# A change to a kernel

A Trainium2 kernel in raw Bass. Each change is traced through the code before it is run; then its result is given, and at the end why.

## The inputs

From the reference program:

~~~python
kernel_name = 'mk_gnn_preln_d2_gnn_r8_7b52c6'
~~~

The reference program's inputs, by name, type and shape:

~~~text
x: float32 [6250, 128]
src: int32 [100000]
dst: int32 [100000]
edge_attr_128: float32 [100000, 128]
L0_gnn_W1_nbr: float32 [128, 128]
L0_gnn_W1_root: float32 [128, 128]
L0_gnn_b1: float32 [128]
L0_gnn_W2_nbr: float32 [128, 128]
L0_gnn_W2_root: float32 [128, 128]
L0_gnn_b2: float32 [128]
L1_gnn_W: float32 [256, 384]
L1_gnn_b: float32 [256]
L1_gnn_gamma: float32 [256]
L1_gnn_beta: float32 [256]
~~~

## The kernel

This version passes the check below. Parts that the changes do not touch are left out, as marked.

~~~python
import concourse.bass as bass
from concourse import mybir
from contextlib import ExitStack
def build_gnn(nc, x, src_cols, dst_cols, src_rows, dst_rows, edge_t, w1n, w1r, w2n, w2r, b1, b2,
              wab, wc, lb, gamma_beta, out, edges):
    F32, BF16, I32, I16 = mybir.dt.float32, mybir.dt.bfloat16, mybir.dt.int32, mybir.dt.int16
    ALU = mybir.AluOpType
    ACT = mybir.ActivationFunctionType
    AX = mybir.AxisListType
    ds = bass.ds
    P = 128
    NP, F = x.shape
    NT = NP // P
    NB = 7
    NI = NT // NB
    GT = 4
    GE = GT * P
    NG = edge_t.shape[0]
    TILES = NG * GT
    E = edges
    SL = 4
    ITER = NG // SL
    H2 = 2 * F
# ... lines 24 to 33 stand in the diff
        def sb(name, shape, dt=F32):
            return ctx.enter_context(nc.sbuf_tensor(name, shape, dt))
        def dram(name, shape, dt=F32):
            return nc.dram_tensor(name, shape, dt).ap()
        def sem(name):
            return ctx.enter_context(nc.semaphore(name))
        h_tab = [dram("h0_tab", (NP, F)), dram("h1_tab", (NP, F))]
        p_tab = dram("p_tab", (NP, H2))
        z_tab = dram("z_tab", (NG, P, 2 * GE))
# ... lines 43 to 46 left out
        X = sb("X", [P, NT, F])
        H = sb("H", [P, NT, F])
        Q = sb("Q", [P, 3, NT, H2], BF16)
# ... lines 50 to 55 left out
        WAB = sb("WAB", [P, 2 * H2])
        WC = sb("WC", [P, H2])
        B1, B2 = sb("B1", [P, F]), sb("B2", [P, F])
        LB = sb("LB", [P, 2])
        GB = sb("GB", [P, 4])
        iota_i = sb("iota_i", [P, F], I32)
        iota = sb("iota", [P, F])
        upper = sb("upper", [P, F])
# ... lines 64 to 66 left out
        wneg = sb("wneg", [P, NT])
        wpos = sb("wpos", [P, NT])
        words = sb("words", [1, NG], I32)
        words2 = sb("words2", [1, NG], I32)
        inv_deg = sb("inv_deg", [P, NT])
        ones = sb("ones", [P, P])
        ones_bf = sb("ones_bf", [P, P], BF16)
        bn = sb("bn", [P, 24])
        ARENA = 11776
        arena = sb("arena", [P, ARENA])
        q_space = Q[:].rearrange("p a b c -> p (a b c)").bitcast(F32)
        def carve(space, at, *shape, dt=F32):
            n = 1
            for d in shape:
                n *= d
            w = n if dt in (F32, I32) else n // 2
            assert at + w <= space.shape[1], (at, w)
            v = space[:, at:at + w]
            if dt != F32:
                v = v.bitcast(dt)
            if len(shape) == 2:
                v = v.rearrange("p (a b) -> p a b", a=shape[0])
            elif len(shape) == 3:
                v = v.rearrange("p (a b c) -> p a b c", a=shape[0], b=shape[1])
            return v, at + w
        AGG, _ = carve(arena, 0, NT, F + 1)
# ... lines 93 to 107 left out
        group_at, a = carve(q_space, a, NG)
        rows, a = carve(q_space, a, SL * GT, F)
        onehot, a = carve(q_space, a, 2, GE)
        hs, a = carve(q_space, a, F)
        hst, a = carve(q_space, a, F)
        winhot, a = carve(q_space, a, WT, NT, dt=BF16)
        ranked, a = carve(q_space, a, WT * NT)
        rank, a = carve(q_space, a, WT)
        hist, a = carve(q_space, a, TILES)
# ... lines 117 to 135 stand in the diff
            return PS[:, ds(bank, 1), cols].rearrange("p a f -> p (a f)")
        def banks(n):
            return PS[:, n:n + 2, :].rearrange("p a b -> p (a b)")[:, 0:NB * F]
        def bc(ap, n):
            return ap.unsqueeze(2).to_broadcast([ap.shape[0], ap.shape[1], n])
        def rep(ap, n):
# ... lines 142 to 147 stand in the diff
            k.source, k.h_ready, k.stored = sem(f"{name}_source"), sem(f"{name}_h_ready"), sem(f"{name}_stored")
        def norm_sems(k, name):
            k.centred, k.squared = sem(f"{name}_centred"), sem(f"{name}_squared")
            k.squares_used = sem(f"{name}_squares_used")
            k.var, k.root = sem(f"{name}_var"), sem(f"{name}_root")
        in_idx, in_x, in_w = sem("in_idx"), ring("in_x", NI), sem("in_w")
# ... lines 154 to 166 left out
        for c in range(2):
            k = Sems()
            k.onehot_ready, k.sum_ready = sem(f"conv{c}_onehot_ready"), sem(f"conv{c}_sum_ready")
            k.sum_added = sem(f"conv{c}_sum_added")
# ... lines 171 to 184 left out
        pq.turned, pq.evicted, pq.product = sem("pq_turned"), sem("pq_evicted"), sem("pq_product")
        pq.p_ready, pq.p_stored = sem("pq_p_ready"), ring("pq_p_stored", 2)
        pq.part, pq.rest = ring("pq_part", 3), ring("pq_rest", 2)
        srt = Sems()
        srt.win_ready, srt.winhot_ready = sem("sort_win_ready"), sem("sort_winhot_ready")
        srt.hist_ready, srt.hist_taken = sem("sort_hist_ready"), sem("sort_hist_taken")
        srt.total_ready, srt.hist_turned = sem("sort_total_ready"), sem("sort_hist_turned")
        srt.hist_t_ready, srt.base_summed, srt.base_ready = (
            sem("sort_hist_t_ready"), sem("sort_base_summed"), sem("sort_base_ready"))
        srt.base_stored, srt.base_in = sem("sort_base_stored"), sem("sort_base_in")
        srt.passed_ready, srt.words_summed = sem("sort_passed_ready"), sem("sort_words_summed")
        srt.words_ready = sem("sort_words_ready")
        srt.ranked, srt.pos_ready = sem("sort_ranked"), sem("sort_pos_ready")
        p1 = Sems()
        p1.oht_ready, p1.oht_used, p1.z_ready = sem("pass1_oht_ready"), sem("pass1_oht_used"), sem("pass1_z_ready")
        p1.done, p1.stats_done = sem("pass1_done"), sem("pass1_stats_done")
        p1.edges_landed, p1.z_stored = ring("pass1_edges_landed", SL), ring("pass1_z_stored", SL)
        norm = Sems()
# ... lines 203 to 215 stand in the diff
        def stepper(eng, s, base=0):
            n = [0]
            def step(ins):
                n[0] += 1
                ins.then_inc(s, 1)
                eng.wait_ge(s, base + n[0])
            step.n = n
            return step
        def windows(eng, g, words=words):
            word = nc.values_load(words[0:1, ds(g, 1)], engines=(eng.engine,), min_val=0,
                                  max_val=64 * (NT - 1) + NT - 1,
                                  skip_runtime_bounds_check_because="src and dst lie in the padded nodes")
            return eng.snap(word // 64), eng.snap(word % 64 + 1)
        def window(w):
            return nc.s_assert_within(w, 0, NT - 1,
                                      skip_runtime_bounds_check_because="src and dst lie in the padded nodes")
        def tick(eng, reg):
            eng.reg_add(reg, reg, 1)
            return eng.snap(reg, min_val=1, max_val=NG * NT)
        def in_turn(eng, lag, body):
            lead = max(1, -(-lag // SL))
            for i in range(lead):
                for s in range(SL):
                    body(i, s)
            with eng.Fori(lead, ITER) as i:
                for s in range(SL):
# ... lines 242 to 247 stand in the diff
            if isinstance(i, int) and not 0 <= i < ITER:
                return None
            return i, s
        def rows_of(tab, i):
            return tab[ds(i * (NB * P), NB * P), :].rearrange("(j p) f -> p j f", p=P)
        def sorted_rows(g):
            return m_tab[ds(g * GE, GE), :].rearrange("(t p) f -> p t f", p=P)
        def columns(tab, g):
            return tab[:, ds(g * GT, GT)]
# ... lines 257 to 280 left out
        def _(sp):
# ... lines 282 to 316 left out
            def load_edges(g, s):
                sp.dma_start(ebuf[:, s, :], square(edge_t, g)).then_inc(p1.edges_landed[s], 16)
                sp.dma_start(d16[:, s, :], row16(dst16_tab, g)).then_inc(p1.edges_landed[s], 16)
# ... lines 320 to 323 left out
            def edges_in_z_out(i, s):
                g = i * SL + s
                if not (isinstance(i, int) and i == ITER - 1):
                    sp.wait_ge(p1.done, g + SL + 1)
                    load_edges(g + SL, s)
                sp.wait_ge(p1.z_ready, g + SL + 1)
                sp.dma_start(square(z_tab, g), zb[:, s, :]).then_inc(p1.z_stored[s], 16)
            with sp.Fori(0, ITER - 1) as i:
                for s in range(SL):
                    edges_in_z_out(i, s)
            for s in range(SL):
                edges_in_z_out(ITER - 1, s)
# ... lines 336 to 355 stand in the diff
                             ).then_inc(fin.out[i % 3], 16)
            all_stored(sp, fin.out)
        @block.gpsimd
        def _(pool):
            nc.gpsimd.iota(iota_i[:], pattern=[[1, F]], base=0, channel_multiplier=0).then_inc(iota_done, 1)
            nc.gpsimd.iota(win_i[:, 0, :], pattern=[[-P, NT]], base=0, channel_multiplier=0).then_inc(iota_done, 1)
            nc.gpsimd.iota(win_i[:, 1, :], pattern=[[P, NT]], base=0, channel_multiplier=1).then_inc(iota_done, 1)
            nc.gpsimd.iota(group_at_i, pattern=[[GE, NG]], base=0, channel_multiplier=0).then_inc(iota_done, 1)
            nc.gpsimd.memset(ones[:], 1.0)
            nc.gpsimd.memset(ones_bf[:], 1.0)
            nc.gpsimd.memset(AGG, 0.0).then_inc(agg_zeroed, 1)
            def gather_all(n, table, buf, width, freed, before):
                for g in range(NG):
                    s = g % SL
                    if g >= SL:
                        pool.wait_ge(freed, before + g - SL + 1)
                        pool.sem_inc(wait_done, 1)
# ... lines 373 to 379 left out
            gather_all(0, h_tab[0], rows, F, conv[0].group_done, 0)
            pool.wait_ge(node[0].h_ready, NI)
            nc.gpsimd.memset(AGG, 0.0).then_inc(agg_zeroed, 1)
            pool.wait_ge(node[0].stored, 16 * NI)
            gather_all(1, h_tab[1], rows, F, conv[1].group_done, 0)
            all_stored(pool, pq.p_stored)
            gather_all(2, p_tab, prow, H2, p1.done, SL)
            pool.wait_ge(p1.done, NG + SL)
# ... lines 388 to 394 stand in the diff
                    nc.gpsimd.indirect_dma_start(m_tab, bass.IndirectOffsetOnAxis(pos_i[:, t:t + 1], 0),
                                                 mrow[:, s, k, :], None).then_inc(ms.scattered[s], 16)
                if g == 0:
                    pool.wait_ge(p1.stats_done, NG)
                    for q in range(SL):
                        pool.wait_ge(p1.z_stored[q], 16 * ITER)
                    nc.gpsimd.memset(MSUM.rearrange("p a b -> p (a b)"), 0.0).then_inc(sg.sums_zeroed, 1)
        @block.scalar
        def _(act):
            def squares(k):
                for i in range(NI):
                    act.wait_ge(k.centred, i + 1)
                    if i >= 2:
                        act.wait_ge(k.squares_used, i - 1)
# ... lines 409 to 412 left out
            for c in range(2):
# ... lines 414 to 419 left out
                if c == 0:
                    act.sem_inc(srt.hist_taken, 1)
                with act.Fori(0, ITER) as i:
                    act.wait_ge(n.root_turned, i + 1)
                    act.sem_inc(wait_done, 1)
# ... lines 425 to 463 left out
            def evict(i, s):
                g = i * SL + s
                act.wait_ge(p1.done, g + SL + 1)
                if not (isinstance(i, int) and i == 0):
                    act.wait_ge(p1.z_stored[s], i * 16)
                    act.wait_ge(p1.stats_done, g - SL + 1)
                for h in range(2):
                    ins = nc.scalar.activation(zb[:, s, h * GE:(h + 1) * GE], PS[:, 2 * s + h, :], ACT.Identity,
                                               bias=LB[:, h:h + 1])
                ins.then_inc(p1.z_ready, 1)
            all_stored(act, pq.p_stored)
            act.wait_ge(pq.part[2], CH)
            act.sem_inc(p1.z_ready, SL)
# ... lines 477 to 511 stand in the diff
            step = stepper(dve, chain)
            dve.wait_ge(iota_done, 4)
            step(v.tensor_copy(iota[:], iota_i[:]))
            step(v.tensor_copy(wneg[:], win_i[:, 0, :]))
            step(v.tensor_copy(wpos[:], win_i[:, 1, :]))
            step(v.tensor_scalar(ident[:], iota[:], wpos[:, 0:1], None, ALU.is_equal))
            step(v.tensor_copy(group_at, group_at_i))
            step(v.tensor_scalar(upper[:], iota[:], wpos[:, 0:1], None, ALU.is_gt))
            v.tensor_copy(upper_bf[:], upper[:]).then_inc(consts, 1)
# ... lines 521 to 528 left out
            def layer_norm(k, out_ready):
                step(v.tensor_scalar(stat[:, 1, :], stat[:, 0, :], -1.0 / F, None, ALU.mult))
                for i in range(NI + 1):
                    if i < NI:
                        t = slice(i * NB, (i + 1) * NB)
                        v.tensor_tensor(H[:, t, :], X[:, t, :], bc(stat[:, 1, t], F), ALU.add).then_inc(k.centred, 1)
# ... lines 535 to 560 left out
            def add_sums(k, n, w):
# ... lines 562 to 565 left out
                v.tensor_tensor(a, a, pair_sums((n + 1) % 2, cols), ALU.add).then_inc(k.sum_added, 1)
            def sum_by_window(k, g, pair, before):
                lo, hi = windows(dve, g)
                with dve.Fori(lo, hi) as w:
                    n, w = tick(dve, pair), window(w)
                    v.scalar_tensor_tensor(onehot[:, ds(n % 2, 1), :].rearrange("p a (t b) -> p (a t) b", b=P),
                                           bc(dst_f[:, ds(g * GT, GT)], P), wneg[:, ds(w, 1)],
                                           rep(iota[:], GT), ALU.add, ALU.is_equal).then_inc(k.onehot_ready, 1)
# ... lines 574 to 578 left out
            def place_by_rank(i):
                dve.wait_ge(srt.ranked, i + 1)
                at = dve.snap(i * 3)
                v.tensor_tensor(ranked.rearrange("p (h b) -> p h b", h=2), PS[:, 4:6, 0:WT * NT // 2],
                                winhot.rearrange("p (h a) b -> p h (a b)", h=2), ALU.mult).then_inc(srt_step, 1)
                dve.wait_ge(srt_step, at + 1)
                v.tensor_reduce(rank, ranked.rearrange("p (a b) -> p a b", b=NT), AX.X, ALU.add).then_inc(srt_step, 1)
                dve.wait_ge(srt_step, at + 2)
                v.tensor_copy(pos_i[:, ds(i * WT, WT)], rank).then_inc(srt_step, 1)
                dve.wait_ge(srt_step, at + 3)
# ... lines 589 to 608 stand in the diff
            dve.wait_ge(words_in, 16)
            dve.wait_ge(floats_ready, 1)
            step(v.tensor_scalar(pos_i[:], src_i[:], 7, None, ALU.logical_shift_right))
            v.tensor_copy(src_win, pos_i[:]).then_inc(srt.win_ready, 1)
            dve.wait_ge(srt.win_ready, 1)
            for c in range(2):
                k, n = conv[c], node[c]
                dve.wait_ge(agg_zeroed, c + 1)
                dve.sem_inc(k.sum_added, 1)
                pair, before = dve.alloc_register(f"dve_pair{c}"), dve.alloc_register(f"dve_before{c}")
                dve.reg_mov(pair, 0)
                dve.reg_mov(before, 0)
                v.memset(PS[:, 0, 0:F + 1], 0.0).then_inc(k.sum_ready, 1)
# ... lines 622 to 673 left out
            def onehot_by_window(i, s, pair):
                lo, hi = windows(dve, i * SL + s)
# ... lines 676 to 681 left out
            def count_z(g, s, valid=GE):
                dve.wait_ge(p1.z_ready, g + SL + 1)
                for h in range(2):
                    ins = v.bn_stats(stats[:, h, ds(g, 1), :].rearrange("p a b -> p (a b)"),
                                     zb[:, s, h * GE:h * GE + valid])
                ins.then_inc(p1.stats_done, 1)
            dve.wait_ge(pq.part[2], CH)
            all_stored(dve, pq.p_stored)
            pair = dve.alloc_register("dve_pair2")
            dve.reg_mov(pair, 0)
            def pass1(i, s):
                if back(i, s, 0):
                    onehot_by_window(i, s, pair)
                at = back(i, s, 1)
# ... lines 696 to 698 left out
                if s == SL - 1 and not (isinstance(i, int) and i == ITER):
                    x = X[:, ds(i, 1), :].rearrange("p a f -> p (a f)")
                    v.tensor_tensor(x, x, H[:, ds(i, 1), :].rearrange("p a f -> p (a f)"), ALU.add)
            in_turn(dve, 1, pass1)
            dve.wait_ge(p1.stats_done, NG)
            nst = stepper(dve, norm.step)
            for h in range(2):
                nst(v.bn_aggr(bn[:, 2 * h:2 * h + 2], stats[:, h].rearrange("p a b -> p (a b)")))
            mv = bn[:, 0:4].rearrange("p (h k) -> p k h", k=2)
            v.tensor_scalar(bn[:, 4:6], mv[:, 1, :], EPS, None, ALU.add).then_inc(norm.var, 1)
            dve.wait_ge(norm.root, 1)
# ... lines 710 to 773 stand in the diff
                    dve.wait_ge(fin.out[i % 3], 16 * (i // 3))
                v.tensor_tensor(outs[:, i % 3, :], banks(4 + i % 2 * 2), node_tiles(X, i), ALU.add
                                ).then_inc(fin.added, 1)
        @block.tensor
        def _(pe):
            mm, turn = nc.tensor.matmul, nc.tensor.transpose
# ... lines 780 to 785 left out
            for c in range(2):
                k, n = conv[c], node[c]
                pair = pe.alloc_register(f"pe_pair{c}")
                pe.reg_mov(pair, 0)
                wn, wr, b = (W1N, W1R, B1) if c == 0 else (W2N, W2R, B2)
                pe.sem_inc(n.root_turned, 1)
                if c == 1:
                    pe.wait_ge(srt.total_ready, 1)
# ... lines 794 to 811 stand in the diff
                       ).then_inc(srt.words_summed, 1)
                with pe.Fori(0, ITER) as i:
                    for s in range(SL):
                        lo, hi = windows(pe, i * SL + s)
                        pe.wait_ge(rows_landed[s], i * (16 * GT) + 16 * GT * (c * ITER + 1))
                        with pe.Fori(lo, hi):
                            m = tick(pe, pair)
                            pe.wait_ge(k.onehot_ready, m)
                            pe.wait_ge(k.sum_added, m)
                            hot = onehot[:, ds(m % 2, 1), :].rearrange("p a e -> p (a e)")
                            for t in range(GT):
                                ins = mm(pair_sums(m % 2, slice(0, F)), rows[:, s * GT + t, :],
                                         hot[:, t * P:(t + 1) * P], start=t == 0, stop=t == GT - 1,
                                         skip_group_check=True)
                            high = hot.bitcast(BF16).rearrange("p (e k) -> p e k", k=2)
                            for t in range(GT if c == 0 else 0):
                                ins = mm(pair_sums(m % 2, slice(F, F + 1)),
                                         high[:, t * P:(t + 1) * P, 1:2].rearrange("p e k -> p (e k)"),
                                         ones_bf[:, 0:1], start=t == 0, stop=t == GT - 1, skip_group_check=True)
                            ins.then_inc(k.sum_ready, 1)
                        mm(PS[:, 7, 0:1], ones_bf[:], ones_bf[:, 0:1], start=True, stop=True).then_inc(k.group_done, 1)
                        if s == 1:
                            pe.wait_ge(srt.winhot_ready, i + (1 + c * ITER))
                            if c == 0:
                                for t in range(WT):
                                    ins = mm(PS[0:NT, 5, t:t + 1], winhot[:, t, :], ones_bf[:, 0:1],
                                             start=True, stop=True)
                                ins.then_inc(srt.hist_ready, 1)
                            else:
                                pe.wait_ge(srt.base_in, i * 16 + 16)
                                for h in range(2):
# ... lines 843 to 845 left out
                                    ins = mm(PS[:, 4 + h, 0:cols], ones[0:1, :], brow[0:1, h * cols:(h + 1) * cols],
# ... lines 847 to 851 left out
                        elif s == 2:
                            pe.wait_ge(n.root_lhs, i + 1)
                            mm(PS[:, 3, 0:F], hst, wr[:], start=True, stop=False)
                            ins = mm(PS[:, 3, 0:F], ones[0:1, :], b[0:1, :], start=False, stop=c == 0)
# ... lines 856 to 871 left out
            def turn_h(i):
# ... lines 873 to 875 left out
                for j in range(NB):
                    ins = turn(place(0, j), H[:, i * NB + j, :], ident[:])
                ins.then_inc(pq.turned, 1)
            turn_h(0)
            for c in range(CH):
# ... lines 881 to 886 left out
                for j in range(j0, j1):
                    bank = PS[:, 2 + 3 * (c % 2) + j - j0, :]
                    ins = mm(bank, ht[:, i % 2, j * F:(j + 1) * F], WAB[:], start=True, stop=True)
# ... lines 890 to 893 left out
            pair = pe.alloc_register("pe_pair2")
            pe.reg_mov(pair, 0)
            with pe.Fori(0, ITER) as i:
                for s in range(SL):
                    g = i * SL + s
                    lo, hi = windows(pe, g)
                    pe.wait_ge(p1.edges_landed[s], i * 32 + 32)
                    pe.wait_ge(p1.z_ready, g + 1)
                    for h in range(2):
                        mm(PS[:, 2 * s + h, :], WC[:, h * F:(h + 1) * F], ebuf[:, s, :], start=True, stop=False,
                           skip_group_check=True)
                    with pe.Fori(lo, hi) as w:
                        m, w = tick(pe, pair), window(w)
                        pe.wait_ge(p1.oht_ready, m)
                        hot = oht[:, ds(m % 2, 1), :].rearrange("p a e -> p (a e)")
                        for h in range(2):
                            for j in range(3):
                                part = Q[:, j, ds(w, 1), h * F:(h + 1) * F].rearrange("p a b -> p (a b)")
                                ins = mm(PS[:, 2 * s + h, :], part, hot, start=False, stop=False,
                                         skip_group_check=True)
                        ins.then_inc(p1.oht_used, 1)
                    pe.wait_ge(rows_landed[s], i * (16 * GT) + 16 * GT * (2 * ITER + 1))
                    for t in range(GT):
                        for h in range(2):
                            ins = mm(PS[:, 2 * s + h, t * P:(t + 1) * P],
# ... lines 919 to 949 stand in the diff
                    pe.wait_ge(fin.added, i - 1)
                for j in range(NB):
                    ins = turn(place(4 + i % 2 * 2, j), MSUM[:, i * NB + j, :], ident[:])
                ins.then_inc(fin.turned, 1)
def kernel(x, src, dst, edge_attr_128, L0_gnn_W1_nbr, L0_gnn_W1_root, L0_gnn_b1, L0_gnn_W2_nbr,
# ... lines 955 to 959 left out
    P, GE = 128, 512
    N, F = x.shape
    E = src.shape[0]
    NP = -(-N // P) * P
    NG = -(-E // GE)
# ... lines 965 to 970 left out
    sp, dp = padded(src, EP, N), padded(dst, EP, N)
# ... lines 972 to 991 left out
~~~

## The check

Each version is built for the chip and then run in the instruction-level simulator with its race detector on. The run must end, and the outputs must be finite and agree with the reference within bounds. A version can fail by a data race, a semaphore race, a deadlock, NaN or inf, wrong values, a read of memory that it has not written, or a refusal by the build. The simulator fills memory that was never written with NaN and refuses most reads of bytes that still belong to an earlier tile. The race detector takes semaphore waits and drains, with what follows from them, as order. Queue order serves between TensorE's matmuls and transposes, except in the row-tile case below; on another engine it does not order a compute instruction's write after an earlier compute instruction's read, whatever the distance. It also counts as data races, when nothing orders them, two engines on one PSUM bank and 32-partition quadrant, reads included; two matmuls from different row tiles of one tiling mode into one bank and quadrant; and two Pool instructions in which different Q7 cores both read or both write the same 16 partitions, the cores being counted from each operand's start partition. A wait on an engine's compute instruction covers its earlier compute instructions. Most reads of SBUF or PSUM bytes last written under another tensor's name are refused, padding included.

## Change 1, to the kernel above

~~~diff
--- before.py
+++ after.py
@@ -24,10 +24,24 @@
     MW = F + 4
     WT = 16
     KB = 112
+    BATCH = [(0, 4), (4, 7)]
+    NBT = len(BATCH)
+    BG = KB // GT
+    FIRST = (BATCH[0][1] - BATCH[0][0]) * BG
+    RZ = 8
+    DITER = NG // RZ
+    MR = 7
+    PER = 2 * MR
+    MID = 15
+    MIDS = FIRST // PER
+    OFF = [0, 2, 4, 6, 7, 9, 11, 13, PER]
+    LAST = NG - FIRST
+    SD = 4
     EPS = 1e-5
     SUBS = [(0, 3), (3, 5), (5, 7)]
     CH = len(SUBS) * NI
     assert NI * NB == NT and ITER * SL == NG and NG % 4 == 0 and NT == ITER
+    assert FIRST % PER == 0 and LAST % MR == 0 and MID * RZ >= FIRST + RZ and MID + MIDS < DITER
     HALF = NG // 2
     ctx = ExitStack()
     with ctx:
@@ -117,19 +131,19 @@
         brow, a = carve(q_space, a, WT * NT)
         hist_t, a = carve(q_space, a, TILES // KB * NT)
         base_s, a = carve(q_space, a, TILES // KB * NT)
-        total, a = carve(q_space, a, 4)
-        total_rep, a = carve(q_space, a, KB)
+        total, a = carve(q_space, a, 4, NBT)
+        total_rep, a = carve(q_space, a, NBT, KB)
         passed, a = carve(q_space, a, 2, NG)
         stat, a = carve(q_space, a, 6, NT)
         o_s, a = carve(q_space, a, 2, NB * F)
         src_win = stats[:].rearrange("p a b c -> p (a b c)")[:, 0:TILES]
-        zin, a = carve(q_space, 0, SL, 2 * GE)
-        soft, a = carve(q_space, a, SL, 2 * GE)
-        msg_t, a = carve(q_space, a, 2, GE)
-        mrow, a = carve(q_space, a, SL, GT, MW)
-        mrow_in, a = carve(q_space, a, SL, GT, MW)
-        shot, a = carve(q_space, a, 2, GE)
-        MSUM, _ = carve(arena, 0, NT, F)
+        zin, a = carve(q_space, 0, RZ, 2 * GE)
+        mrow, a = carve(q_space, a, RZ, GT, MW)
+        mrow_in, a = carve(q_space, a, MR, GT, MW)
+        shot, a = carve(q_space, a, SD, GE)
+        MSUM, a = carve(arena, 0, NT, F)
+        soft, a = carve(arena, a, RZ, GE)
+        msg_t, a = carve(arena, a, 2, GE)
         outs, _ = carve(q_space, 0, 3, NB * F)
         PS = ctx.enter_context(nc.psum_tensor("PS", [P, 8, 512], F32))
         def pair_sums(bank, cols):
@@ -142,6 +156,9 @@
             return ap.unsqueeze(1).to_broadcast([ap.shape[0], n, ap.shape[1]])
         class Sems:
             pass
+        class Mid:
+            def __init__(self, k):
+                self.k = k
         def ring(name, n):
             return [sem(f"{name}{k}") for k in range(n)]
         def table_sems(k, name):
@@ -203,13 +220,13 @@
         norm.step, norm.var, norm.root = sem("norm_step"), sem("norm_var"), sem("norm_root")
         norm.ready = sem("norm_ready")
         ms = Sems()
-        ms.z_in, ms.act_step, ms.dve_step = ring("msg_z_in", SL), sem("msg_act_step"), sem("msg_dve_step")
-        ms.abs_ready, ms.ln_ready, ms.gate_ready = sem("msg_abs_ready"), sem("msg_ln_ready"), sem("msg_gate_ready")
-        ms.soft_ready, ms.msg_t_ready, ms.turned = sem("msg_soft_ready"), sem("msg_t_ready"), sem("msg_turned")
+        ms.z_in, ms.act_step, ms.dve_step = ring("msg_z_in", RZ), sem("msg_act_step"), sem("msg_dve_step")
+        ms.abs_ready, ms.ln_ready, ms.soft_ready = sem("msg_abs_ready"), sem("msg_ln_ready"), sem("msg_soft_ready")
+        ms.msg_t_ready, ms.turned = sem("msg_t_ready"), sem("msg_turned")
         ms.row_ready, ms.scattered, ms.pads_zeroed = (
-            sem("msg_row_ready"), ring("msg_scattered", SL), sem("msg_pads_zeroed"))
+            sem("msg_row_ready"), ring("msg_scattered", RZ), sem("msg_pads_zeroed"))
         sg = Sems()
-        sg.row_in, sg.hot_ready, sg.sums_zeroed = ring("sum_row_in", SL), sem("sum_hot_ready"), sem("sum_zeroed")
+        sg.row_in, sg.hot_ready, sg.sums_zeroed = ring("sum_row_in", MR), sem("sum_hot_ready"), sem("sum_zeroed")
         sg.sum_ready, sg.sum_added, sg.summed = sem("sum_ready"), sem("sum_added"), sem("sum_summed")
         fin = Sems()
         fin.turned, fin.added, fin.out = sem("fin_turned"), sem("fin_added"), ring("fin_out", 3)
@@ -242,6 +259,43 @@
                     body(i, s)
             for n in range(lag):
                 body(ITER + n // SL, n % SL)
+        def in_eights(eng, lag, body):
+            for d in range(MID + 1):
+                if d in (0, MID):
+                    for s in range(RZ):
+                        body(d, s)
+                elif d == 1:
+                    with eng.Fori(1, MID) as i:
+                        for s in range(RZ):
+                            body(i, s)
+            with eng.Fori(1, MIDS - 1) as k:
+                for s in range(RZ):
+                    body(Mid(k), s)
+            for n in range((MID + MIDS - 1) * RZ, NG + lag):
+                body(n // RZ, n % RZ)
+        def back8(d, s, n):
+            m = -((s - n) // RZ)
+            s = s - n + m * RZ
+            if isinstance(d, int):
+                d -= m
+                return (d, s) if 0 <= d and d * RZ + s < NG else None
+            if isinstance(d, Mid):
+                return (Mid(d.k - m) if m else d), s
+            return (d - m if m else d), s
+        def group_of(d, s):
+            return (d.k + MID) * RZ + s if isinstance(d, Mid) else d * RZ + s
+        def eight_of(d):
+            return d.k + MID if isinstance(d, Mid) else d
+        def sorted_of(d, s):
+            if isinstance(d, int):
+                if not MID <= d < MID + MIDS:
+                    return []
+                k = d - MID
+            elif isinstance(d, Mid):
+                k = d.k
+            else:
+                return []
+            return [(k * PER + o, o % MR, k * 2 + o // MR) for o in range(OFF[s], OFF[s + 1])]
         def back(i, s, n):
             k = -((s - n) // SL)
             i, s = i - k if k else i, s - n + k * SL
@@ -336,20 +390,37 @@
             for s in range(SL):
                 sp.wait_ge(p1.z_stored[s], 16 * ITER)
             sp.wait_ge(p1.done, NG + SL)
-            with sp.Fori(0, ITER) as i:
-                for s in range(SL):
-                    g = i * SL + s
-                    sp.wait_ge(ms.soft_ready, g + 1)
+            def load_sorted(j, q):
+                sp.dma_start(mrow_in[:, q], sorted_rows(j)).then_inc(sg.row_in[q], 16)
+            def refill(d, s):
+                for j, q, u in sorted_of(d, s):
+                    if isinstance(j, int) and j == 0:
+                        for p in range(RZ):
+                            sp.wait_ge(ms.scattered[p], 16 * GT * (FIRST // RZ))
+                        for p in range(MR):
+                            load_sorted(p, p)
+                    if not (isinstance(j, int) and j + MR >= FIRST):
+                        sp.wait_ge(sg.summed, j + 1)
+                        load_sorted(j + MR, q)
+            def pass2(d, s):
+                at = back8(d, s, 0)
+                if at:
+                    g = group_of(*at)
+                    sp.wait_ge(ms.msg_t_ready, g + 1)
                     sp.dma_start(zin[:, s, :], square(z_tab, g)).then_inc(ms.z_in[s], 16)
-            for s in range(SL):
-                sp.wait_ge(ms.scattered[s], 16 * GT * ITER)
-            for s in range(SL):
-                sp.dma_start(mrow_in[:, s], sorted_rows(s)).then_inc(sg.row_in[s], 16)
-            with sp.Fori(0, ITER - 1) as i:
-                for s in range(SL):
-                    g = i * SL + s
-                    sp.wait_ge(sg.summed, g + 1)
-                    sp.dma_start(mrow_in[:, s], sorted_rows(g + SL)).then_inc(sg.row_in[s], 16)
+                at = back8(d, s, 3)
+                if at:
+                    refill(*at)
+            in_eights(sp, 3, pass2)
+            for s in range(RZ):
+                sp.wait_ge(ms.scattered[s], 16 * GT * len(range(s, NG, RZ)))
+            sp.wait_ge(sg.summed, FIRST)
+            for q in range(MR):
+                load_sorted(FIRST + q, q)
+            with sp.Fori(0, LAST // MR - 1) as t:
+                for q in range(MR):
+                    sp.wait_ge(sg.summed, t * MR + (FIRST + q + 1))
+                    load_sorted(t * MR + (FIRST + MR + q), q)
             for i in range(NI):
                 sp.wait_ge(fin.added, i + 1)
                 sp.dma_start(rows_of(out, i), outs[:, i % 3, :].rearrange("p (j f) -> p j f", f=F)
@@ -388,7 +459,7 @@
             nc.gpsimd.memset(mrow[:, :, :, F:MW].rearrange("p a b c -> p (a b) c"), 0.0).then_inc(ms.pads_zeroed, 1)
             pool.wait_ge(srt.pos_ready, ITER)
             for g in range(NG):
-                s = g % SL
+                s = g % RZ
                 pool.wait_ge(ms.row_ready, g + 3)
                 for k in range(GT):
                     t = g * GT + k
@@ -477,35 +548,53 @@
             in_turn(act, 0, evict)
             act.wait_ge(norm.var, 1)
             nc.scalar.activation(bn[:, 6:8], bn[:, 4:6], ACT.Sqrt).then_inc(norm.root, 1)
-            def softened(i, s):
-                g = i * SL + s
+            def gates(d, s):
+                act.wait_ge(ms.z_in[s], eight_of(d) * 16 + 16)
+                nc.scalar.activation(zin[:, s, 0:GE], zin[:, s, 0:GE], ACT.Sigmoid, bias=bn[:, 10:11], scale=bn[:, 8:9])
+            def size(d, s):
+                g = group_of(d, s)
+                act.wait_ge(ms.msg_t_ready, g + 1)
+                nc.scalar.activation(soft[:, s, :], zin[:, s, GE:2 * GE], ACT.Abs, bias=bn[:, 11:12], scale=bn[:, 9:10]
+                                     ).then_inc(ms.abs_ready, 1)
+            def small_power(d, s):
+                g = group_of(d, s)
                 act.wait_ge(ms.abs_ready, g + 1)
                 nc.scalar.activation(soft[:, s, :], soft[:, s, :], ACT.Exp, scale=-1.0).then_inc(ms.act_step, 1)
+            def logarithm(d, s):
+                g = group_of(d, s)
                 act.wait_ge(ms.act_step, g + 1)
                 nc.scalar.activation(soft[:, s, :], soft[:, s, :], ACT.Ln, bias=1.0).then_inc(ms.ln_ready, 1)
-            def gate(i, s):
-                g = i * SL + s
-                act.wait_ge(ms.soft_ready, g + SL + 1)
-                nc.scalar.activation(soft[:, s, 0:GE], soft[:, s, 0:GE], ACT.Exp, scale=-1.0
-                                     ).then_inc(ms.gate_ready, 1)
-            def take_rows(i, s):
-                g, q = i * SL + s, s % 2
+            def take_rows(d, s):
+                g, q = group_of(d, s), s % 2
                 act.wait_ge(ms.turned, g + 3)
-                if not (isinstance(i, int) and i == 0):
-                    act.wait_ge(ms.scattered[s], i * (16 * GT))
+                if not (isinstance(d, int) and d == 0):
+                    act.wait_ge(ms.scattered[s], eight_of(d) * (16 * GT))
                 nc.scalar.copy(mrow[:, s, :, 0:F], PS[:, 2 + q, :].rearrange("p (a b) -> p a b", b=F))
                 nc.scalar.copy(mrow[:, s, :, F:F + 1].rearrange("p a b -> p (a b)"), columns(src_f, g)
                                ).then_inc(ms.row_ready, 1)
-            def pass2(i, s):
-                for n, stage in ((0, softened), (1, gate), (3, take_rows)):
-                    at = back(i, s, n)
+            def four(d, s, stage):
+                for n in range(SL):
+                    at = back8(d, s + n, 0)
                     if at:
                         stage(*at)
-            nc.scalar.preload_act_table_set("natural_log_exp_and_others")
+            def pass2(d, s):
+                def rows(n):
+                    at = back8(d, s + n, SL)
+                    if at:
+                        take_rows(*at)
+                if s % SL == 0:
+                    four(d, s, gates)
+                    rows(0)
+                    four(d, s, size)
+                    rows(1)
+                    four(d, s, small_power)
+                    rows(2)
+                    four(d, s, logarithm)
+                    rows(3)
             act.wait_ge(norm.ready, 1)
             act.wait_ge(ms.pads_zeroed, 1)
             act.sem_inc(ms.row_ready, 2)
-            in_turn(act, 3, pass2)
+            in_eights(act, SL, pass2)
         @block.vector
         def _(dve):
             v = nc.vector
@@ -589,20 +678,27 @@
                 dve.sem_inc(srt.pos_ready, 1)
             def sort_tables():
                 dve.wait_ge(srt.hist_taken, ITER + 1)
-                step(v.tensor_reduce(total[0:NT, 0:1], hist[0:NT, :], AX.X, ALU.add))
-                v.tensor_scalar(total_rep[0:NT, :], ones[0:NT, 0:KB], total[0:NT, 0:1], None, ALU.mult
-                                ).then_inc(srt.total_ready, 1)
+                for b, (k0, k1) in enumerate(BATCH):
+                    step(v.tensor_reduce(total[0:NT, 0, b:b + 1], hist[0:NT, k0 * KB:k1 * KB], AX.X, ALU.add))
+                for b in range(NBT):
+                    ins = v.tensor_scalar(total_rep[0:NT, b, :], ones[0:NT, 0:KB], total[0:NT, 0, b:b + 1], None, ALU.mult)
+                ins.then_inc(srt.total_ready, 1)
                 dve.wait_ge(srt.hist_turned, 1)
                 v.tensor_copy(hist_t[0:KB, :], PS[0:KB, 4, 0:TILES // KB * NT]).then_inc(srt.hist_t_ready, 1)
-                step(v.tensor_copy(total[0:NT, 1:2], PS[0:NT, 6, 0:1]))
-                step(v.tensor_tensor(total[0:NT, 2:3], total[0:NT, 1:2], total[0:NT, 0:1], ALU.add))
-                step(v.tensor_scalar(total[0:NT, 3:4], total[0:NT, 1:2], 1.0 - GE, None, ALU.add))
-                step(v.tensor_scalar(passed[0:NT, 0, :], group_at[0:NT, :], total[0:NT, 2:3], 64.0, ALU.is_ge, ALU.mult))
-                step(v.tensor_scalar(passed[0:NT, 1, :], group_at[0:NT, :], total[0:NT, 3:4], None, ALU.is_ge))
+                step(v.tensor_copy(total[0:NT, 1, :], PS[0:NT, 6, 0:NBT]))
+                step(v.tensor_tensor(total[0:NT, 2, :], total[0:NT, 1, :], total[0:NT, 0, :], ALU.add))
+                step(v.tensor_scalar(total[0:NT, 3, :], total[0:NT, 1, :], 1.0 - GE, None, ALU.add))
+                for b, (k0, k1) in enumerate(BATCH):
+                    at, g = group_at[0:NT, 0:(k1 - k0) * BG], slice(k0 * BG, k1 * BG)
+                    step(v.tensor_scalar(passed[0:NT, 0, g], at, total[0:NT, 2, b:b + 1], 64.0, ALU.is_ge, ALU.mult))
+                    step(v.tensor_scalar(passed[0:NT, 1, g], at, total[0:NT, 3, b:b + 1], None, ALU.is_ge))
                 v.tensor_tensor(passed[0:NT, 0, :], passed[0:NT, 0, :], passed[0:NT, 1, :], ALU.add
                                 ).then_inc(srt.passed_ready, 1)
                 dve.wait_ge(srt.base_summed, 1)
-                v.tensor_copy(base_s[0:KB, :], PS[0:KB, 5, 0:TILES // KB * NT]).then_inc(srt.base_ready, 1)
+                for k0, k1 in BATCH:
+                    ins = v.tensor_scalar(base_s[0:KB, k0 * NT:k1 * NT], PS[0:KB, 5, k0 * NT:k1 * NT],
+                                          float(k0 * KB * P), None, ALU.add)
+                ins.then_inc(srt.base_ready, 1)
                 dve.wait_ge(srt.words_summed, 1)
                 v.tensor_scalar(words2[:], PS[0:1, 6, 0:NG], -1.0, None, ALU.add).then_inc(srt.words_ready, 1)
             dve.wait_ge(natural_stored, 32)
@@ -710,64 +806,68 @@
             inverse_root(nst, bn[:, 4:6], bn[:, 6:8], bn[:, 14:16], bn[:, 16:18])
             nst(v.tensor_tensor(bn[:, 8:10], bn[:, 14:16], GB[:, 0:2], ALU.mult))
             nst(v.tensor_tensor(bn[:, 18:20], mv[:, 0, :], bn[:, 8:10], ALU.mult))
-            nst(v.tensor_tensor(bn[:, 10:12], GB[:, 2:4], bn[:, 18:20], ALU.subtract))
-            nst(v.tensor_scalar(bn[:, 12:13], bn[:, 8:9], -1.0, None, ALU.mult))
-            v.tensor_scalar(bn[:, 13:14], bn[:, 10:11], -1.0, None, ALU.mult).then_inc(norm.ready, 1)
-            def take_z(i, s):
-                g = i * SL + s
-                dve.wait_ge(ms.z_in[s], i * 16 + 16)
-                if not (isinstance(i, int) and i == 0):
-                    dve.wait_ge(ms.gate_ready, g - SL + 1)
-                v.tensor_scalar(zin[:, s, 0:GE], zin[:, s, 0:GE], bn[:, 12:13], bn[:, 13:14], ALU.mult, ALU.add
-                                ).then_inc(ms.dve_step, 1)
-                v.tensor_scalar(zin[:, s, GE:2 * GE], zin[:, s, GE:2 * GE], bn[:, 9:10], bn[:, 11:12],
-                                ALU.mult, ALU.add).then_inc(ms.dve_step, 1)
-                dve.wait_ge(ms.dve_step, g * 2 + 2)
-                v.tensor_scalar(soft[:, s, :].bitcast(I32), zin[:, s, :].bitcast(I32), 0x7FFFFFFF, None,
-                                ALU.bitwise_and).then_inc(ms.abs_ready, 1)
-            def soften(i, s):
-                g = i * SL + s
-                dve.wait_ge(ms.ln_ready, g + 1)
-                v.scalar_tensor_tensor(soft[:, s, :], zin[:, s, :], 0.0, soft[:, s, :], ALU.max, ALU.add
-                                       ).then_inc(ms.soft_ready, 1)
-            def message(i, s):
-                g, q = i * SL + s, s % 2
-                dve.wait_ge(ms.gate_ready, g + 1)
-                dve.wait_ge(ms.turned, g + 1)
-                v.tensor_tensor(msg_t[:, q, :], soft[:, s, 0:GE], soft[:, s, GE:2 * GE], ALU.mult
-                                ).then_inc(ms.msg_t_ready, 1)
-            def pass2(i, s):
-                for n, stage in ((0, take_z), (1, soften), (2, message)):
-                    at = back(i, s, n)
-                    if at:
-                        stage(*at)
-            dve.wait_ge(norm.ready, 1)
-            dve.sem_inc(ms.soft_ready, SL)
-            in_turn(dve, 2, pass2)
-            pair, before = dve.alloc_register("dve_pair3"), dve.alloc_register("dve_before3")
+            v.tensor_tensor(bn[:, 10:12], GB[:, 2:4], bn[:, 18:20], ALU.subtract).then_inc(norm.ready, 1)
+            pair = dve.alloc_register("dve_pair3")
+            past = [dve.alloc_register(f"dve_before3_{k}") for k in range(SD - 1)]
             dve.reg_mov(pair, 0)
-            dve.reg_mov(before, 0)
+            for p in past:
+                dve.reg_mov(p, 0)
             def add_sum(n):
                 dve.wait_ge(sg.sum_ready, n)
                 dve.wait_ge(sg.sum_added, n)
-                a = MSUM[:, ds(dve.snap(before, min_val=0, max_val=NT - 1), 1), :].rearrange("p a b -> p (a b)")
-                v.tensor_tensor(a, a, pair_sums((n + 1) % 2, slice(0, F)), ALU.add).then_inc(sg.sum_added, 1)
+                at = dve.snap(past[-1], min_val=0, max_val=NT - 1)
+                a = MSUM[:, ds(at, 1), :].rearrange("p a b -> p (a b)")
+                v.tensor_tensor(a, a, PS[:, ds((n + 1) % SD + SD, 1), 0:F].rearrange("p a b -> p (a b)"), ALU.add
+                                ).then_inc(sg.sum_added, 1)
+                for k in range(SD - 2, 0, -1):
+                    dve.reg_mov(past[k], past[k - 1])
+            def sum_sorted(j, q, u):
+                lo, hi = windows(dve, j, words2)
+                dve.wait_ge(sg.row_in[q], u * 16 + 16)
+                src = mrow_in[:, q, :, F:F + 1].rearrange("p a b -> p (a b)")
+                with dve.Fori(lo, hi) as w:
+                    n, w = tick(dve, pair), window(w)
+                    v.scalar_tensor_tensor(shot[:, ds(n % SD, 1), :].rearrange("p a (t b) -> p (a t) b", b=P),
+                                           bc(src, P), wneg[:, ds(w, 1)], rep(iota[:], GT),
+                                           ALU.add, ALU.is_equal).then_inc(sg.hot_ready, 1)
+                    add_sum(n)
+                    dve.reg_mov(past[0], w)
+            def scale_z(d, s):
+                g = group_of(d, s)
+                dve.wait_ge(ms.abs_ready, g + 1)
+                v.tensor_scalar(zin[:, s, GE:2 * GE], zin[:, s, GE:2 * GE], bn[:, 9:10], bn[:, 11:12],
+                                ALU.mult, ALU.add).then_inc(ms.dve_step, 1)
+            def soften(d, s):
+                g = group_of(d, s)
+                dve.wait_ge(ms.ln_ready, g + 1)
+                dve.wait_ge(ms.dve_step, g + 1)
+                v.scalar_tensor_tensor(soft[:, s, :], zin[:, s, GE:2 * GE], 0.0, soft[:, s, :], ALU.max, ALU.add
+                                       ).then_inc(ms.soft_ready, 1)
+            def message(d, s):
+                g, q = group_of(d, s), s % 2
+                dve.wait_ge(ms.soft_ready, g + 1)
+                dve.wait_ge(ms.turned, g + 1)
+                v.tensor_tensor(msg_t[:, q, :], zin[:, s, 0:GE], soft[:, s, :], ALU.mult).then_inc(ms.msg_t_ready, 1)
+            def pass2(d, s):
+                for n, stage in ((0, scale_z), (1, soften), (2, message)):
+                    at = back8(d, s, n)
+                    if at:
+                        stage(*at)
+                if back8(d, s, 0):
+                    for j, q, u in sorted_of(d, s):
+                        sum_sorted(j, q, u)
+            dve.wait_ge(norm.ready, 1)
+            dve.sem_inc(ms.msg_t_ready, RZ)
+            for k in range(1, SD):
+                v.memset(PS[:, SD + (k + 1) % SD, 0:F], 0.0).then_inc(sg.sum_ready, 1)
             dve.wait_ge(sg.sums_zeroed, 1)
             dve.sem_inc(sg.sum_added, 1)
-            v.memset(PS[:, 0, 0:F], 0.0).then_inc(sg.sum_ready, 1)
-            with dve.Fori(0, ITER) as i:
-                for s in range(SL):
-                    lo, hi = windows(dve, i * SL + s, words2)
-                    dve.wait_ge(sg.row_in[s], i * 16 + 16)
-                    src = mrow_in[:, s, :, F:F + 1].rearrange("p a b -> p (a b)")
-                    with dve.Fori(lo, hi) as w:
-                        n, w = tick(dve, pair), window(w)
-                        v.scalar_tensor_tensor(shot[:, ds(n % 2, 1), :].rearrange("p a (t b) -> p (a t) b", b=P),
-                                               bc(src, P), wneg[:, ds(w, 1)], rep(iota[:], GT),
-                                               ALU.add, ALU.is_equal).then_inc(sg.hot_ready, 1)
-                        add_sum(n)
-                        dve.reg_mov(before, w)
-            add_sum(tick(dve, pair))
+            in_eights(dve, 2, pass2)
+            with dve.Fori(0, LAST // MR) as t:
+                for q in range(MR):
+                    sum_sorted(t * MR + (FIRST + q), q, t + 2 * MIDS)
+            for k in range(SD - 1):
+                add_sum(tick(dve, pair))
             for i in range(NI):
                 dve.wait_ge(fin.turned, i + 1)
                 if i >= 3:
@@ -794,18 +894,20 @@
                     blocks = TILES // KB
                     for blk in range(blocks):
                         turn(PS[0:KB, 4, blk * NT:(blk + 1) * NT], hist[0:NT, blk * KB:(blk + 1) * KB], ident[0:NT, 0:NT])
-                    mm(PS[0:NT, 6, 0:1], upper[0:NT, 0:NT], total[0:NT, 0:1], start=True, stop=True
+                    mm(PS[0:NT, 6, 0:NBT], upper[0:NT, 0:NT], total[0:NT, 0, :], start=True, stop=True
                        ).then_inc(srt.hist_turned, 1)
                     pe.wait_ge(srt.hist_t_ready, 1)
-                    mm(PS[0:KB, 5, 0:blocks * NT].rearrange("p (k w) -> p k w", w=NT), total_rep[0:NT, :],
-                       rep(upper[0:NT, 0:NT], blocks), start=True, stop=False, skip_group_check=True)
-                    mm(PS[0:KB, 5, 0:blocks * NT], upper[0:KB, 0:KB], hist_t[0:KB, :], start=False, stop=False,
+                    mm(PS[0:KB, 5, 0:blocks * NT], upper[0:KB, 0:KB], hist_t[0:KB, :], start=True, stop=False,
                        skip_group_check=True)
-                    for blk in range(blocks - 1):
-                        rest = blocks - 1 - blk
-                        ins = mm(PS[0:KB, 5, (blk + 1) * NT:blocks * NT].rearrange("p (k w) -> p k w", w=NT),
-                                 ones[0:KB, 0:KB], rep(hist_t[0:KB, blk * NT:(blk + 1) * NT], rest),
-                                 start=False, stop=rest == 1, skip_group_check=True)
+                    for bt, (k0, k1) in enumerate(BATCH):
+                        ins = mm(PS[0:KB, 5, k0 * NT:k1 * NT].rearrange("p (k w) -> p k w", w=NT),
+                                 total_rep[0:NT, bt, :], rep(upper[0:NT, 0:NT], k1 - k0), start=False, stop=False,
+                                 skip_group_check=True)
+                        for blk in range(k0, k1 - 1):
+                            rest = k1 - 1 - blk
+                            ins = mm(PS[0:KB, 5, (blk + 1) * NT:k1 * NT].rearrange("p (k w) -> p k w", w=NT),
+                                     ones[0:KB, 0:KB], rep(hist_t[0:KB, blk * NT:(blk + 1) * NT], rest),
+                                     start=False, stop=bt == NBT - 1 and rest == 1, skip_group_check=True)
                     ins.then_inc(srt.base_summed, 1)
                     pe.wait_ge(srt.passed_ready, 1)
                     mm(PS[0:1, 6, 0:NG], ones[0:NT, 0:1], passed[0:NT, 0, :], start=True, stop=True
@@ -919,31 +1021,42 @@
                                      prow[:, s * GT + t, h * F:(h + 1) * F], ident[:], start=False, stop=t == GT - 1,
                                      skip_group_check=True)
                     ins.then_inc(p1.done, 1)
-            def turn_msg(i, s):
-                g, q = i * SL + s, s % 2
-                pe.wait_ge(ms.msg_t_ready, g + 1)
+            pair = pe.alloc_register("pe_pair3")
+            pe.reg_mov(pair, 0)
+            def sum_sorted(j, q):
+                lo, hi = windows(pe, j, words2)
+                with pe.Fori(lo, hi):
+                    m = tick(pe, pair)
+                    pe.wait_ge(sg.hot_ready, m)
+                    pe.wait_ge(sg.sum_added, m)
+                    for t in range(GT):
+                        hot = shot[:, ds(m % SD, 1), t * P:(t + 1) * P].rearrange("p a e -> p (a e)")
+                        ins = mm(PS[:, ds(m % SD + SD, 1), 0:F].rearrange("p a b -> p (a b)"), mrow_in[:, q, t, 0:F],
+                                 hot, start=t == 0, stop=t == GT - 1)
+                    ins.then_inc(sg.sum_ready, 1)
+                mm(PS[:, 0, 0:1], ones_bf[:], ones_bf[:, 0:1], start=True, stop=True).then_inc(sg.summed, 1)
+            def turn_msg(d, s):
+                g, q = group_of(d, s), s % 2
+                pe.wait_ge(ms.msg_t_ready, g + (RZ + 1))
                 pe.wait_ge(ms.row_ready, g + 1)
                 for t in range(GT):
                     ins = turn(PS[:, 2 + q, t * P:(t + 1) * P], msg_t[:, q, t * P:(t + 1) * P], ident[:])
                 ins.then_inc(ms.turned, 1)
+            def pass2(d, s):
+                at = back8(d, s, 2)
+                if at:
+                    turn_msg(*at)
+                if back8(d, s, 0):
+                    for j, q, u in sorted_of(d, s):
+                        sum_sorted(j, q)
             pe.wait_ge(norm.ready, 1)
             pe.sem_inc(ms.turned, 2)
-            in_turn(pe, 0, turn_msg)
-            pair = pe.alloc_register("pe_pair3")
-            pe.reg_mov(pair, 0)
-            with pe.Fori(0, ITER) as i:
-                for s in range(SL):
-                    lo, hi = windows(pe, i * SL + s, words2)
-                    with pe.Fori(lo, hi):
-                        m = tick(pe, pair)
-                        pe.wait_ge(sg.hot_ready, m)
-                        pe.wait_ge(sg.sum_added, m)
-                        for t in range(GT):
-                            hot = shot[:, ds(m % 2, 1), t * P:(t + 1) * P].rearrange("p a e -> p (a e)")
-                            ins = mm(pair_sums(m % 2, slice(0, F)), mrow_in[:, s, t, 0:F], hot,
-                                     start=t == 0, stop=t == GT - 1)
-                        ins.then_inc(sg.sum_ready, 1)
-                    mm(PS[:, 7, 0:1], ones_bf[:], ones_bf[:, 0:1], start=True, stop=True).then_inc(sg.summed, 1)
+            in_eights(pe, 2, pass2)
+            with pe.Fori(0, LAST // MR) as t:
+                for q in range(MR):
+                    sum_sorted(t * MR + (FIRST + q), q)
+            for k in range(SD - 1):
+                tick(pe, pair)
             pe.wait_ge(sg.sum_added, pe.snap(tick(pe, pair) + 1))
             for i in range(NI):
                 if i >= 2:
~~~

### Trace

1. Hunks in order.
 - Constants: BATCH, FIRST, RZ, MR, PER, MID, OFF, SD.
 - Carves: `total` and `total_rep` gain a batch axis; `zin` and `mrow` get 8 slots, `mrow_in` 7, `shot` 4; `soft` and `msg_t` move to `arena` behind MSUM.
 - Mid class; rings z_in and scattered at 8, row_in at 7; gate_ready gone.
 - Helpers in_eights, back8, group_of, eight_of, sorted_of.
 - SP: zin loads paced by msg_t_ready, refills inside pass 2, then a tail.
 - Pool: `s = g % RZ` only.
 - ACT: Sigmoid, Abs, Exp, Ln in fours, then take_rows.
 - DVE sort tables per batch; DVE pass 2 with the window sums inside it, and `sums_zeroed` waited before it.
 - PE: base matmuls per batch; turns with lag 2, sums interleaved, PSUM banks 4 to 7.

2. Numbers. `TILES // KB` is 7 blocks by BATCH, so TILES = 784, NG = 196, ITER = NT = 49, NI = 7. BG = 28, FIRST = 112, LAST = 84, MIDS = 8, DITER = 24. The asserts: 112 % 14 = 0, 84 % 7 = 0, 120 >= 120, 23 < 24. All hold.

3. Space, with F = 128 and MW = 132. q_space holds 3*49*256/2 = 18816 words. zin 8192, mrow 8*4*132 = 4224, mrow_in 7*528 = 3696 and shot 2048 make 18160. Arena: 6272 + 4096 + 1024 = 11392, against 11776. Both carves pass their assert, by 656 and 384 words.

4. Loop cover. in_eights runs d = 0, Fori 1..14, d = 15, Mid k = 1..6 (d = 16..21), then flat steps from 22*8 = 176 to 195 + lag. back8(Mid(1), 0, 3) gives Mid(0), slot 5, meaning d = 15. sorted_of yields k = 0 at int 15, k = 1..6 in Mid and k = 7 at int 22; 8*14 = 112 sums. The counts agree with FIRST.

5. Could refill read rows not yet scattered? At j == 0 SP waits `ms.scattered[p]` at 16*4*14 on all 8 slots, which is groups 0 to 111. Group 112+p cannot add early: take_rows there waits `eight_of(d) * (16 * GT)` = 896 before row_ready rises. Batch 0 holds positions below 448 tiles = 112 groups, and batch 1 bases get `float(k0 * KB * P)` = 57344 added. The wait covers the rows read.

6. Sort tables. `total[0:NT, 0, b:b + 1]` is written with step() for both batches before total_rep reads it; the last total_rep instruction increments total_ready, and a wait on it covers the earlier one. The base matmul with start=True covers columns 0:343 of bank 5, and later pieces add within them, per batch. Every write in that group uses the same bank and the same partitions, and only the first has start=True, so nothing clears the bits part-way.

7. soft in arena. Does ACT overwrite pass 1 buffers still in use? Lines placing those buffers are left out. SP waits `p1.z_stored[s]` at 16*ITER and `p1.done` at NG + SL before any zin load, and gates() waits z_in before size() runs on the same engine; a store still reading zb would therefore be finished. Those waits precede the first write to soft.

8. zin reuse. SP's group g waits msg_t_ready g+1; the primer `dve.sem_inc(ms.msg_t_ready, RZ)` gives 8, so groups 0 to 7 load at once and group 8 needs message 0, the last reader of slot 0. This start depends on DVE reaching the primer, which stands right after `dve.wait_ge(norm.ready, 1)`, an increment of its own. Slot reuse is ordered.

9. The moved wait. DVE now does, in order: the primer, three memsets of banks 6, 7 and 4, `dve.wait_ge(sg.sums_zeroed, 1)`, `dve.sem_inc(sg.sum_added, 1)`, `in_eights(dve, 2, pass2)`. Before the change this wait stood after `in_turn(dve, 2, pass2)`. Who increments sums_zeroed? Pool's MSUM memset, under `if g == 0:`, inside `for g in range(NG)`, after `pool.wait_ge(ms.row_ready, g + 3)` and the scatters of group 0. The diff alters only `s = g % RZ` there. Can row_ready reach 3 while DVE waits?

10. Trip 0 by hand.
 - row_ready: ACT adds 2 at the start, so 3 needs take_rows(0).
 - take_rows(0) waits `ms.turned` at 0 + 3 = 3. PE adds 2, so 3 needs turn_msg(0).
 - turn_msg(0) waits `ms.msg_t_ready` at 0 + (8 + 1) = 9. The primer gives 8, so 9 needs message(0).
 - message(0) runs on DVE in `in_eights(dve, 2, pass2)`, behind the wait on sums_zeroed.

 The ring is DVE, Pool, ACT, PE, DVE. ACT itself gets through gates, size, small_power and logarithm for groups 0 to 3, since those need only z_in, msg_t_ready up to 4, and its own steps; in the second four it needs msg_t_ready 5 to 8, and `rows(0)` there blocks on turned = 3 in take_rows(0).

11. sums_zeroed appears in one increment, the Pool memset; Pool's left-out lines belong to gather_all or stand just before its first call. No primer is one larger than counted. The cycle has no exit.

12. Remaining places. The banks 6, 7 and 4 memsets follow stats_done at NG, which followed z_ready and so ACT's reads of those banks. PE's sum slots use `m % SD + SD`, banks 4 to 7; turns use banks 2 and 3; the summed marker uses bank 0. The drain of 3 add_sum calls matches three primed sum_ready counts. The total number of semaphores cannot be formed from the printed lines; about ten are added.

13. Weighing. Nothing in the earlier phases shows a fault, and the cycle in step 10 holds on every schedule, because each link is a semaphore wait rather than a timing. The forecast is that pass 2 stops at its first group: DVE waits for a zeroed MSUM, and Pool zeroes MSUM only after the first message row, which DVE has to produce. Wrong values or races later in pass 2 would not be reached.

Verdict before the run: it deadlocks (chance of passing: 3 in 100).

### Result

The version deadlocked.

~~~text
DeadlockException: Deadlock detected!
simulate(): machine quiescent with 17 timeline(s) still parked — deadlock:
  core 0 I-11966: parked on SemWait { wait: SyncWait { sync_type: semaphore, id: 219, ant_name: Some("msg_turned"), wait_mode: sem_ge_imm, wait_value: Some(3), wait_reg: None }, receive_overhead_ns: 8 }
  core 0 I-14268: parked on SemWait { wait: SyncWait { sync_type: semaphore, id: 238, ant_name: Some("sum_zeroed"), wait_mode: sem_ge_imm, wait_value: Some(1), wait_reg: None }, receive_overhead_ns: 11 }
  core 0 I-19427: parked on SemWait { wait: SyncWait { sync_type: semaphore, id: 218, ant_name: Some("msg_t_ready"), wait_mode: sem_ge_imm, wait_value: Some(9), wait_reg: None }, receive_overhead_ns: 12 }
[cut]
~~~

## Trying a fix

Step 10 found it: `msg_turned` 3, `sum_zeroed` 1 and `msg_t_ready` 9 are its ACT, DVE and PE links; the rest is cut. Zeroing MSUM before Pool's row loop opens it. Separately, PE's end wait asks N+5 of `sum_added`, which reaches N+4, so one tick goes.

~~~diff
--- before.py
+++ after.py
@@ -459,4 +459,8 @@
             nc.gpsimd.memset(mrow[:, :, :, F:MW].rearrange("p a b c -> p (a b) c"), 0.0).then_inc(ms.pads_zeroed, 1)
             pool.wait_ge(srt.pos_ready, ITER)
+            pool.wait_ge(p1.stats_done, NG)
+            for q in range(SL):
+                pool.wait_ge(p1.z_stored[q], 16 * ITER)
+            nc.gpsimd.memset(MSUM.rearrange("p a b -> p (a b)"), 0.0).then_inc(sg.sums_zeroed, 1)
             for g in range(NG):
                 s = g % RZ
@@ -466,9 +470,4 @@
                     nc.gpsimd.indirect_dma_start(m_tab, bass.IndirectOffsetOnAxis(pos_i[:, t:t + 1], 0),
                                                  mrow[:, s, k, :], None).then_inc(ms.scattered[s], 16)
-                if g == 0:
-                    pool.wait_ge(p1.stats_done, NG)
-                    for q in range(SL):
-                        pool.wait_ge(p1.z_stored[q], 16 * ITER)
-                    nc.gpsimd.memset(MSUM.rearrange("p a b -> p (a b)"), 0.0).then_inc(sg.sums_zeroed, 1)
         @block.scalar
         def _(act):
@@ -1056,5 +1055,5 @@
                 for q in range(MR):
                     sum_sorted(t * MR + (FIRST + q), q)
-            for k in range(SD - 1):
+            for k in range(SD - 2):
                 tick(pe, pair)
             pe.wait_ge(sg.sum_added, pe.snap(tick(pe, pair) + 1))
~~~

Pool's moved waits need only pass 1, so `sums_zeroed` rises without a message row; they and `p1.done` likely cover the arena's old users. For N sums, `sum_added` ends at 1 + N + 3 = N+4, and two PE ticks plus the last one and its +1 now ask exactly that. No space or semaphore is added. The risk left is a race or wrong values in the interleaved pass, which has not yet run. Chance of passing: 83 in 100.

The patched version passed the check.

The run confirms that the two mends together pass; the patched version was not run on a chip, and no run tested either hunk alone, so the second fault rests on the count of increments. The patch cures the fault. It gives up issuing group 0's scatters ahead of the MSUM memset. The forecast's "likely cover the arena's old users" guessed at left-out carve lines; the run reported no race there. Another place to mend is DVE's `sums_zeroed` wait, which could stand just before its first window sum.

## Why change 1 failed

A wait can end only if the increments it needs to reach its count do not depend on code behind that wait. The code shows the ring: outside it, `sums_zeroed` gets nothing, and the primers give `row_ready` 2 of 3, `turned` 2 of 3 and `msg_t_ready` 8 of 9, so each of the four waits stays one short. Before the change, DVE's wait stood after its `in_turn(dve, 2, pass2)`, so the first message row was made before DVE asked for a zeroed MSUM, and the same Pool lines were safe.

The second fault has its own rule: a closing wait may ask for no more than all increments together, the primer included. The old depth of 2 needed no extra tick ahead of PE's last one; a depth of 4 needs `SD - 2`.

A chip would hang too; the Trainium skill's page on debugging hangs names unsatisfiable semaphore waits as a cause.

The trace in hindsight. Steps 9 to 11 decided it, and what they say of the ring holds.

Step 12 is incomplete. "The drain of 3 add_sum calls matches three primed sum_ready counts" holds, but PE's closing wait on sum_added was not counted. The patched version asks one less there. Step 7 rested on left-out lines for the pass 1 buffers; the failing run stopped too early to settle it, and the patched version ran through with no race reported.

To carry over. When a wait is moved ahead of a loop, follow the increments it needs back through every primed semaphore to see whether they need any trip of that loop. When a pipeline's depth changes, recount the closing wait against all increments, primer included.
